# Conditioned two-layer expert feed-forward with low-rank adapters over 64 samples

A Trainium2 kernel in raw Bass, and a series of changes to it. Each change is traced through the code, then its result is given.

The vector engine first lists the adapters in use, and a loop over that plan folds each adapter's weights with `ag1` into `folded`, one unit of 128 rows at a time through a ring of four slots and two PSUM banks. The main pipeline then takes 32 tiles of two samples: the tensor engine mixes channels through `wc`, forms the base and routed low-rank products, turns the result and applies the second layer's adapters. Each fp32 operand of a product is split into a high and a low float32r part; the scalar engine writes the tiles' high parts, and the vector engine or GpSimd writes the low parts. Five engine streams run separately, with stages of neighbouring tiles interleaved. Only semaphore counts, mostly a fixed number per tile, order writers and readers across engines.

## The inputs

The reference program's inputs, by name, type and shape:

~~~text
x: float32 [64, 64, 1024]
itok_B_0_15: int32 [64]
itok_B_3_7: int32 [64]
L0_cond_weights: float32 [16, 64, 64]
L0_ffn_W_base: float32 [1024, 1024]
L0_ffn_b_base: float32 [1024]
L0_ffn_W_gate: float32 [8, 1024]
L0_ffn_A: float32 [8, 16, 1024]
L0_ffn_B: float32 [8, 1024, 16]
L1_cond_weight: float32 [8, 1024, 1024]
L1_ffn_A: float32 [8, 16, 1024]
L1_ffn_B: float32 [8, 1024, 16]
L1_ffn_Wr: float32 [8, 1024]
L1_ffn_br: float32 [8]
~~~

## The kernel

This version passes the check below.

~~~python
from contextlib import ExitStack
import concourse.bass as bass
from concourse import mybir
F32 = mybir.dt.float32
F32R = mybir.dt.float32r
I32 = mybir.dt.int32
U32 = mybir.dt.uint32
ALU = mybir.AluOpType
ACT = mybir.ActivationFunctionType
AX = mybir.AxisListType
P = 128
SAMPLES = 64
CH = 64
D = 1024
KC = D // P
TILES = SAMPLES * CH // P
CONDS = 16
EXPERTS = 8
RANK = 16
HR = EXPERTS * RANK
HG = HR + EXPERTS
NW = HG + D
GROUPS = [(0, 386), (386, 774), (774, NW)]
L1_SCALE = 16.0
RING = 4
UNITS = EXPERTS * KC
W0_PIECES = 10
W0_PIECE = KC * NW // W0_PIECES
TURN_AT = 3
BANKS = 2
def build(nc, x, cond_ids, adapter_ids, w_cond, w0, bias, b0, w1, ag1, b1, br, out):
    with ExitStack() as ctx:
        def sb(name, shape, dt):
            return ctx.enter_context(nc.sbuf_tensor(name, shape, dt))
        def ps(name):
            return ctx.enter_context(nc.psum_tensor(name, [P, 512], F32))
        def sem(name):
            return ctx.enter_context(nc.semaphore(name))
        w0_hi = sb("w0_hi", [P, KC * NW], F32R)
        w0_lo = sb("w0_lo", [P, KC * NW], F32R)
        b0_hi = sb("b0_hi", [P, D], F32R)
        b0_lo = sb("b0_lo", [P, D], F32R)
        b1_hi = sb("b1_hi", [P, D], F32R)
        b1_lo = sb("b1_lo", [P, D], F32R)
        folded = sb("folded", [P, EXPERTS, KC, HG], F32)
        cond_table = sb("cond_table", [P, CONDS, CH], F32)
        bias_rows = sb("bias_rows", [P, D], F32)
        br_rows = sb("br_rows", [P, EXPERTS], F32)
        ids = sb("ids", [1, 2 * SAMPLES], I32)
        identity = sb("identity", [P, P], F32)
        expert_no = sb("expert_no", [P, EXPERTS], F32)
        ring = sb("ring", [P, RING, D], F32)
        yT = sb("yT", [P, 2, 2, D], F32R)
        adapter = sb("adapter", [P, KC, 2, 2, HG], F32R)
        ag1_cut = adapter[:, :, 0, :, :]
        x_hi = sb("x_hi", [P, D], F32R)
        x_lo = sb("x_lo", [P, D], F32R)
        zero_cols = sb("zero_cols", [P, 1], F32)
        wait_col = sb("wait_col", [P, 1], F32)
        wc = sb("wc", [P, 2, P], F32R)
        y32 = sb("y32", [P, D], F32)
        x1T = sb("x1T", [P, KC, 2, 2, CH], F32R)
        scratch = folded[0:1, 0, :, :].rearrange("p k n -> p (k n)")
        EE = EXPERTS * EXPERTS
        asks = scratch[:, 0:EXPERTS * SAMPLES].rearrange("p (e s) -> p e s", e=EXPERTS)
        lower = scratch[:, 512:512 + EE].rearrange("p (e j) -> p e j", e=EXPERTS)
        pairs = scratch[:, 576:576 + EE].rearrange("p (j e) -> p j e", j=EXPERTS)
        ids_f = scratch[:, 640:640 + SAMPLES]
        used = scratch[:, 704:712]
        used_before = scratch[:, 712:720]
        used_no = scratch[:, 720:728]
        plan_f = scratch[:, 728:737]
        plan = sb("plan", [1, EXPERTS + 1], I32)
        hg = sb("hg", [P, HG], F32)
        max0 = sb("max0", [P, 1], F32)
        top8 = sb("top8", [P, 8], F32)
        top_at = sb("top_at", [P, 8], U32)
        top_no = sb("top_no", [P, 2], F32)
        neg_max0 = sb("neg_max0", [P, 1], F32)
        top_exp = sb("top_exp", [P, 2], F32)
        top_sum = sb("top_sum", [P, 1], F32)
        top_inv = sb("top_inv", [P, 1], F32)
        top_w = sb("top_w", [P, 2], F32)
        route_a = sb("route_a", [P, EXPERTS], F32)
        route_b = sb("route_b", [P, EXPERTS], F32)
        route = sb("route", [P, EXPERTS], F32)
        hw = sb("hw", [P, HR], F32)
        hwT_hi = sb("hwT_hi", [P, P], F32R)
        hwT_lo = sb("hwT_lo", [P, P], F32R)
        low_hi = sb("low_hi", [P, HG], F32)
        low_lo = sb("low_lo", [P, HG], F32)
        lg = sb("lg", [P, HG], F32)
        logits1 = sb("logits1", [P, EXPERTS], F32)
        max1 = sb("max1", [P, 1], F32)
        neg_max1 = sb("neg_max1", [P, 1], F32)
        exp1 = sb("exp1", [P, EXPERTS], F32)
        sum1 = sb("sum1", [P, 1], F32)
        inv1 = sb("inv1", [P, 1], F32)
        score = sb("score", [P, EXPERTS], F32)
        lw = sb("lw", [P, HR], F32)
        lwT_hi = sb("lwT_hi", [P, P], F32R)
        lwT_lo = sb("lwT_lo", [P, P], F32R)
        main_ps = [ps(f"main_ps{g}") for g in range(3)]
        turn_ps = [ps(f"turn_ps{b}") for b in range(2)]
        out_ps = [ps(f"out_ps{b}") for b in range(2)]
        low_ps = ps("low_ps")
        ag1_landed = sem("ag1_landed")
        ids_landed = sem("ids_landed")
        small_landed = sem("small_landed")
        bias_landed = sem("bias_landed")
        plan_step = sem("plan_step")
        unit_landed = [sem(f"unit_landed{s}") for s in range(RING)]
        side_landed = [sem(f"side_landed{s}") for s in range(2)]
        ag1_hi_done = sem("ag1_hi_done")
        ag1_lo_done = sem("ag1_lo_done")
        unit_hi = sem("unit_hi")
        unit_lo = sem("unit_lo")
        unit_done = sem("unit_done")
        unit_copied = sem("unit_copied")
        side_hi = sem("side_hi")
        side_lo = sem("side_lo")
        const_set = sem("const_set")
        expert_no_set = sem("expert_no_set")
        x_landed = [sem(f"x_landed{s}") for s in range(RING)]
        stored = [sem(f"stored{s}") for s in range(RING)]
        x_hi_done = sem("x_hi_done")
        x_lo_done = sem("x_lo_done")
        wc_hi_done = sem("wc_hi_done")
        wc_lo_done = sem("wc_lo_done")
        xb_done = sem("xb_done")
        yT_done = sem("yT_done")
        y_summed = sem("y_summed")
        yT_hi_done = sem("yT_hi_done")
        yT_lo_done = sem("yT_lo_done")
        hg_done = sem("hg_done")
        hg_copied = sem("hg_copied")
        route_step = sem("route_step")
        top_exp_done = sem("top_exp_done")
        hwT_done = sem("hwT_done")
        hwT_hi_done = sem("hwT_hi_done")
        hwT_lo_done = sem("hwT_lo_done")
        main_done = sem("main_done")
        x1_done = sem("x1_done")
        x1T_done = sem("x1T_done")
        x1T_hi_done = sem("x1T_hi_done")
        x1T_lo_done = sem("x1T_lo_done")
        adapter_hi_done = sem("adapter_hi_done")
        adapter_lo_done = sem("adapter_lo_done")
        low_done = sem("low_done")
        halves_summed = sem("halves_summed")
        lg_done = sem("lg_done")
        score_step = sem("score_step")
        exp1_done = sem("exp1_done")
        lwT_done = sem("lwT_done")
        lwT_hi_done = sem("lwT_hi_done")
        lwT_lo_done = sem("lwT_lo_done")
        out_done = sem("out_done")
        final_done = sem("final_done")
        PLAN_STEPS = 11
        ROUTE_STEPS = 11
        SCORE_STEPS = 7
        ag1_raw = folded[:, EXPERTS - 1, :, :]
        side_raw = [y32, bias_rows]
        sides = [(W0_PIECE, w0[:, n * W0_PIECE:(n + 1) * W0_PIECE],
                  w0_hi[:, n * W0_PIECE:(n + 1) * W0_PIECE], w0_lo[:, n * W0_PIECE:(n + 1) * W0_PIECE])
                 for n in range(W0_PIECES)]
        sides += [(D, b0, b0_hi[:, :], b0_lo[:, :]), (D, b1, b1_hi[:, :], b1_lo[:, :])]
        def adapters_in_use(eng):
            eng.wait_ge(plan_step, PLAN_STEPS)
            return eng.value_load(plan[0:1, EXPERTS:EXPERTS + 1], min_val=1, max_val=EXPERTS)
        def adapter_at(eng, n):
            return eng.value_load(plan[0:1, bass.ds(n, 1)], min_val=0, max_val=EXPERTS - 1)
        x1T_flat = x1T[:, :, :, :, :].rearrange("p k s h t -> p (k s h t)")
        unit_cut = [(yT[:, 0, 0, :], yT[:, 0, 1, :]), (yT[:, 1, 0, :], yT[:, 1, 1, :]),
                    (x_hi[:, :], x_lo[:, :]), (x1T_flat[:, 0:D], x1T_flat[:, D:2 * D])]
        w0_hi3 = w0_hi[:, :].rearrange("p (k n) -> p k n", k=KC)
        w0_lo3 = w0_lo[:, :].rearrange("p (k n) -> p k n", k=KC)
        def turned(b):
            return turn_ps[b][:, :].rearrange("p (k s t) -> p k s t", k=KC // 2, s=2)
        def x1T_part(b, part):
            return x1T[:, b * KC // 2:(b + 1) * KC // 2, :, part, :]
        block = ctx.enter_context(nc.Block())
        @block.sync
        def _(sp):
            sp.dma_start(ids[:, SAMPLES:], adapter_ids).then_inc(ids_landed, 16)
            sp.dma_start(ag1_raw.rearrange("p k n -> p (k n)"), ag1).then_inc(ag1_landed, 16)
            in_use = adapters_in_use(sp)
            with sp.Fori(0, in_use) as n:
                e = adapter_at(sp, n)
                for c in range(KC):
                    sp.wait_ge(unit_lo, KC * n + c + 1)
                    sp.dma_start(ring[:, c % RING, :], w1[bass.ds(KC * e + c, 1), :, :].rearrange("a p n -> (a p) n")
                                 ).then_inc(unit_landed[c % RING], 16)
            def load_x(q, r):
                s = r % RING
                sp.dma_start(ring[:, s, :], x[bass.ds(4 * q + r, 1), :, :].rearrange("a p n -> (a p) n")
                             ).then_inc(x_landed[s], 16)
            def store_out(q, r):
                s = r % RING
                sp.wait_ge(final_done, 8 * q + 2 * r + 2)
                sp.dma_start(out[bass.ds(4 * q + r, 1), :, :].rearrange("a p n -> (a p) n"), ring[:, s, :]
                             ).then_inc(stored[s], 16)
            for r in range(RING):
                sp.wait_ge(unit_lo, KC * in_use + r + 1)
                load_x(0, r)
            def iteration(q, r, last=False):
                store_out(q, r - 2)
                if not last:
                    sp.wait_ge(stored[(r - 2) % RING], 16 * q + 16 * ((r - 2) // RING + 1))
                    load_x(q, r + 2)
            with sp.Fori(0, (TILES - 4) // 4) as q:
                for r in range(2, 6):
                    iteration(q, r)
            for r in range(TILES - 2, TILES + 2):
                iteration(0, r, last=True)
            for s in range(RING):
                sp.wait_ge(stored[s], 16 * TILES // RING)
        @block.tensor
        def _(pe):
            def product(dst, st_hi, st_lo, mv_hi, mv_lo, start, stop):
                pe.matmul(dst, st_hi, mv_lo, start=start, stop=False, skip_group_check=True)
                pe.matmul(dst, st_lo, mv_hi, start=False, stop=False, skip_group_check=True)
                return pe.matmul(dst, st_hi, mv_hi, start=False, stop=stop, skip_group_check=True)
            in_use = adapters_in_use(pe)
            pe.wait_ge(ag1_lo_done, 1)
            with pe.Fori(0, in_use) as n:
                for c in range(KC):
                    pe.wait_ge(unit_lo, KC * n + c + 1 + RING)
                    pe.wait_ge(unit_copied, KC * n + c + 1)
                    for oc in range(KC):
                        for part in range(2):
                            mm = pe.matmul(main_ps[c % BANKS][:, 0:2 * HG],
                                           unit_cut[c % RING][part][:, oc * P:(oc + 1) * P],
                                           ag1_cut[:, oc, :, :].rearrange("p h n -> p (h n)"),
                                           start=(oc == 0 and part == 0), stop=(oc == KC - 1 and part == 1))
                    mm.then_inc(unit_done, 1)
            pe.wait_ge(unit_copied, KC * in_use + BANKS)
            pe.wait_ge(side_lo, len(sides))
            pe.wait_ge(const_set, 6)
            def make_yT(q, r, batch):
                later = not isinstance(q, int)
                if batch == 0:
                    pe.wait_ge(x_lo_done, 4 * q + r + 1)
                    pe.wait_ge(wc_lo_done, 8 * q + 2 * r + 2)
                    if r >= 3 or later:
                        pe.wait_ge(lg_done, 8 * q + 2 * (r - 3) + 2)
                for c in range(batch * KC // 2, (batch + 1) * KC // 2):
                    if batch == 1 and c % 2 == 0:
                        pe.wait_ge(y_summed, 16 * q + 4 * r + c // 2 - 1)
                    bank = turn_ps[c // 2 % 2]
                    at = c % 2 * 2 * P
                    pe.matmul(bank[:, at:at + 2 * P], x_hi[:, c * P:(c + 1) * P],
                              wc[:, :, :].rearrange("p h n -> p (h n)"),
                              start=True, stop=False, skip_group_check=True)
                    mm = pe.matmul(bank[:, at:at + P], x_lo[:, c * P:(c + 1) * P], wc[:, 0, :],
                                   start=False, stop=True, skip_group_check=True)
                    if c % 2 == 1:
                        mm.then_inc(yT_done, 1)
            def make_out(q, r):
                pe.wait_ge(lwT_lo_done, 4 * q + r + 1)
                for b in range(2):
                    mm = product(out_ps[b][:, :], lwT_hi[:, :], lwT_lo[:, :],
                                 b1_hi[:, b * 512:(b + 1) * 512], b1_lo[:, b * 512:(b + 1) * 512], True, True)
                    mm.then_inc(out_done, 1)
            def main(q, r, g, k0, k1):
                a, b = GROUPS[g]
                s = r % 2
                for k in range(k0, k1):
                    mm = product(main_ps[g][:, 0:b - a],
                                 yT[:, s, 0, k * P:(k + 1) * P], yT[:, s, 1, k * P:(k + 1) * P],
                                 w0_hi3[:, k, a:b], w0_lo3[:, k, a:b], k == 0, False)
                return mm
            def delta(g):
                a, b = GROUPS[g]
                a0 = max(a, HG)
                return product(main_ps[g][:, a0 - a:b - a], hwT_hi[:, :], hwT_lo[:, :],
                               b0_hi[:, a0 - HG:b - HG], b0_lo[:, a0 - HG:b - HG], False, True)
            def turn_x1(q, r):
                pe.wait_ge(x1_done, 12 * q + 3 * r + 3)
                for c in range(KC):
                    mm = pe.transpose(turn_ps[c // 4][:, (c % 4) * P:(c % 4 + 1) * P],
                                      ring[:, r % RING, c * P:(c + 1) * P], identity[:, :])
                    if c % 4 == 3:
                        mm.then_inc(x1T_done, 1)
            def make_low(q, r):
                pe.wait_ge(adapter_lo_done, 8 * q + 2 * r + 2)
                pe.wait_ge(x1T_lo_done, 8 * q + 2 * r + 2)
                for b, bank in enumerate((low_ps, turn_ps[0])):
                    for k in range(KC):
                        mm = pe.matmul(bank[:, 0:2 * HG], x1T[:, k, b, :, :].rearrange("p h n -> p (h n)"),
                                       adapter[:, k, b, :, :].rearrange("p h n -> p (h n)"),
                                       start=(k == 0), stop=(k == KC - 1))
                    mm.then_inc(low_done, 1)
            def iteration(q, r, l0=True, l1=True, l1_out=True, ahead=True):
                if l1_out:
                    make_out(q, r - 2)
                if ahead:
                    make_yT(q, r + 1, 0)
                first = isinstance(q, int) and r == 0
                if l0:
                    pe.wait_ge(yT_lo_done, 8 * q + 2 * r + 2)
                    if not first:
                        pe.wait_ge(x1_done, 12 * q + 3 * (r - 1) + 1)
                    main(q, r, 0, 0, KC).then_inc(hg_done, 1)
                if ahead:
                    make_yT(q, r + 1, 1)
                if l0:
                    if not first:
                        pe.wait_ge(x1_done, 12 * q + 3 * (r - 1) + 2)
                    main(q, r, 1, 0, TURN_AT)
                if l1:
                    if ahead:
                        pe.wait_ge(y_summed, 16 * q + 4 * (r + 1) + 4)
                    turn_x1(q, r - 1)
                if l0:
                    main(q, r, 1, TURN_AT, KC)
                if l1:
                    if r >= 2 or not isinstance(q, int):
                        pe.wait_ge(lwT_lo_done, 4 * q + r - 1)
                    make_low(q, r - 1)
                if l0:
                    pe.wait_ge(route_step, ROUTE_STEPS * (4 * q + r + 1))
                    if r >= 2 or not isinstance(q, int):
                        pe.wait_ge(final_done, 8 * q + 2 * (r - 2) + 1)
                    pe.transpose(out_ps[0][:, 0:P], hw[:, :], identity[:, :]).then_inc(hwT_done, 1)
                    if not first:
                        pe.wait_ge(x1_done, 12 * q + 3 * (r - 1) + 3)
                    main(q, r, 2, 0, KC)
                if l1:
                    pe.wait_ge(score_step, SCORE_STEPS * (4 * q + r))
                    pe.transpose(low_ps[:, 0:P], lw[:, :], identity[:, :]).then_inc(lwT_done, 1)
                if l0:
                    pe.wait_ge(hwT_lo_done, 4 * q + r + 1)
                    for g in range(3):
                        delta(g).then_inc(main_done, 1)
            make_yT(0, 0, 0)
            make_yT(0, 0, 1)
            pe.wait_ge(y_summed, 4)
            iteration(0, 0, l1=False, l1_out=False)
            iteration(0, 1, l1_out=False)
            with pe.Fori(0, (TILES - 4) // 4) as q:
                for r in range(2, 6):
                    iteration(q, r)
            iteration(0, TILES - 2)
            iteration(0, TILES - 1, ahead=False)
            iteration(0, TILES, l0=False, ahead=False)
            make_out(0, TILES - 1)
        @block.scalar
        def _(act):
            for half in range(2):
                act.dma_start(cond_table[half * CH:(half + 1) * CH, :, :], w_cond).then_inc(small_landed, 16)
            act.dma_start(br_rows[:, :], br.partition_broadcast(P)).then_inc(small_landed, 16)
            act.dma_start(ids[:, 0:SAMPLES], cond_ids).then_inc(small_landed, 16)
            act.wait_ge(ag1_landed, 16)
            act.copy(ag1_cut[:, :, 0, :], ag1_raw).then_inc(ag1_hi_done, 1)
            in_use = adapters_in_use(act)
            with act.Fori(0, in_use) as n:
                for c in range(KC):
                    act.wait_ge(unit_done, KC * n + c + 1)
                    act.wait_ge(unit_landed[c % RING], 32 * n + 16 * (c // RING + 1))
                    act.copy(unit_cut[c % RING][0], ring[:, c % RING, :]).then_inc(unit_hi, 1)
            act.wait_ge(small_landed, 64)
            act.wait_ge(ids_landed, 16)
            act.wait_ge(unit_done, KC * in_use + RING)
            def x_high(q, r):
                act.wait_ge(x_landed[r % RING], 16 * q + 16 * (r // RING + 1))
                if r >= 1 or not isinstance(q, int):
                    act.wait_ge(yT_done, 16 * q + 4 * r)
                act.copy(x_hi[:, :], ring[:, r % RING, :]).then_inc(x_hi_done, 1)
            def cond_high(q, r):
                if r >= 1 or not isinstance(q, int):
                    act.wait_ge(yT_done, 16 * q + 4 * r)
                for b in range(2):
                    c = act.value_load(ids[0:1, bass.ds(8 * q + 2 * r + b, 1)], min_val=0, max_val=CONDS - 1)
                    half = slice(b * CH, (b + 1) * CH)
                    act.copy(wc[half, 0, half], cond_table[half, bass.ds(c, 1), :].rearrange("p a n -> p (a n)")
                             ).then_inc(wc_hi_done, 1)
            def yT_high(q, r):
                if r >= 2 or not isinstance(q, int):
                    act.wait_ge(main_done, 12 * q + 3 * (r - 2) + 3)
                for b in range(2):
                    act.wait_ge(y_summed, 16 * q + 4 * r + 2 * b + 2)
                    act.copy(yT[:, r % 2, 0, b * 512:(b + 1) * 512], y32[:, b * 512:(b + 1) * 512]).then_inc(yT_hi_done, 1)
            def adapter_high(q, r):
                if r >= 1 or not isinstance(q, int):
                    act.wait_ge(low_done, 8 * q + 2 * r)
                for b in range(2):
                    e = act.value_load(ids[0:1, bass.ds(SAMPLES + 8 * q + 2 * r + b, 1)],
                                       min_val=0, max_val=EXPERTS - 1)
                    act.copy(adapter[:, :, b, 0, :],
                             folded[:, bass.ds(e, 1), :, :].rearrange("p a k n -> p (a k) n")
                             ).then_inc(adapter_hi_done, 1)
            def x1T_high(q, r):
                if r >= 1 or not isinstance(q, int):
                    act.wait_ge(low_done, 8 * q + 2 * r)
                for b in range(2):
                    act.wait_ge(x1T_done, 8 * q + 2 * r + b + 1)
                    act.copy(x1T_part(b, 0), turned(b)).then_inc(x1T_hi_done, 1)
            def top_exps(q, r):
                act.wait_ge(route_step, ROUTE_STEPS * (4 * q + r) + 3)
                act.activation(top_exp[:, :], top8[:, 0:2], ACT.Exp, bias=neg_max0[:, 0:1],
                               accum_out=top_sum[:, :]).then_inc(top_exp_done, 1)
            def score_exps(q, r):
                act.wait_ge(score_step, SCORE_STEPS * (4 * q + r) + 3)
                act.activation(exp1[:, :], logits1[:, :], ACT.Exp, bias=neg_max1[:, 0:1],
                               accum_out=sum1[:, :]).then_inc(exp1_done, 1)
            def hwT_high(q, r):
                act.wait_ge(hwT_done, 4 * q + r + 1)
                if r >= 1 or not isinstance(q, int):
                    act.wait_ge(main_done, 12 * q + 3 * r)
                act.copy(hwT_hi[:, :], out_ps[0][:, 0:P]).then_inc(hwT_hi_done, 1)
            def lwT_high(q, r):
                act.wait_ge(lwT_done, 4 * q + r + 1)
                if r >= 1 or not isinstance(q, int):
                    act.wait_ge(out_done, 8 * q + 2 * r)
                act.copy(lwT_hi[:, :], low_ps[:, 0:P]).then_inc(lwT_hi_done, 1)
            def iteration(q, r, l0=True, l1=True, ahead=True, ahead2=True):
                if ahead:
                    yT_high(q, r + 1)
                if l1:
                    x1T_high(q, r - 1)
                if l0:
                    top_exps(q, r)
                if ahead2:
                    x_high(q, r + 2)
                    cond_high(q, r + 2)
                if l0:
                    hwT_high(q, r)
                if l1:
                    score_exps(q, r - 1)
                if l0:
                    adapter_high(q, r)
                if l1:
                    lwT_high(q, r - 1)
            act.wait_ge(const_set, 6)
            x_high(0, 0)
            cond_high(0, 0)
            yT_high(0, 0)
            x_high(0, 1)
            cond_high(0, 1)
            iteration(0, 0, l1=False)
            iteration(0, 1)
            with act.Fori(0, (TILES - 4) // 4) as q:
                for r in range(2, 6):
                    iteration(q, r)
            iteration(0, TILES - 2, ahead2=False)
            iteration(0, TILES - 1, ahead=False, ahead2=False)
            iteration(0, TILES, l0=False, ahead=False, ahead2=False)
        @block.vector
        def _(dve):
            for e in range(EXPERTS):
                last = dve.memset(expert_no[:, e:e + 1], float(e))
            last.then_inc(expert_no_set, 1)
            dve.memset(top_sum[:, :], 0.0).then_inc(unit_lo, RING)
            dve.memset(top_inv[:, :], 0.0).then_inc(unit_done, RING)
            dve.memset(inv1[:, :], 0.0).then_inc(unit_copied, BANKS)
            def plan_after(instruction, step):
                instruction.then_inc(plan_step, 1)
                dve.wait_ge(plan_step, step)
            over_e = [1, EXPERTS, EXPERTS]
            e_rows = expert_no[0:1, :].unsqueeze(2).to_broadcast(over_e)
            e_cols = expert_no[0:1, :].unsqueeze(1).to_broadcast(over_e)
            dve.wait_ge(expert_no_set, 1)
            dve.wait_ge(ids_landed, 16)
            plan_after(dve.tensor_copy(ids_f[:, :], ids[:, SAMPLES:]), 1)
            plan_after(dve.tensor_tensor(asks[:, :, :], ids_f[:, :].unsqueeze(1).to_broadcast([1, EXPERTS, SAMPLES]),
                                         expert_no[0:1, :].unsqueeze(2).to_broadcast([1, EXPERTS, SAMPLES]),
                                         ALU.is_equal), 2)
            plan_after(dve.reduce_max(used[:, :], asks[:, :, :], AX.X), 3)
            plan_after(dve.tensor_tensor(lower[:, :, :], e_cols, e_rows, ALU.is_lt), 4)
            plan_after(dve.tensor_tensor(lower[:, :, :], lower[:, :, :],
                                         used[:, :].unsqueeze(1).to_broadcast(over_e), ALU.mult), 5)
            plan_after(dve.reduce_sum(used_before[:, :], lower[:, :, :], AX.X), 6)
            plan_after(dve.tensor_tensor(used_no[:, :], used[:, :], expert_no[0:1, :], ALU.mult), 7)
            plan_after(dve.tensor_tensor(pairs[:, :, :], used_before[:, :].unsqueeze(1).to_broadcast(over_e),
                                         e_rows, ALU.is_equal), 8)
            plan_after(dve.tensor_tensor(pairs[:, :, :], pairs[:, :, :],
                                         used_no[:, :].unsqueeze(1).to_broadcast(over_e), ALU.mult), 9)
            dve.reduce_sum(plan_f[:, 0:EXPERTS], pairs[:, :, :], AX.X)
            plan_after(dve.reduce_sum(plan_f[:, EXPERTS:], used[:, :], AX.X), 10)
            plan_after(dve.tensor_copy(plan[:, :], plan_f[:, :]), 11)
            dve.wait_ge(ag1_hi_done, 1)
            dve.tensor_tensor(ag1_cut[:, :, 1, :], ag1_raw, ag1_cut[:, :, 0, :], ALU.subtract
                              ).then_inc(ag1_lo_done, 1)
            def sum_unit(n, c, e):
                dve.wait_ge(unit_done, KC * n + c + 1 + RING)
                dve.reduce_sum(folded[:, bass.ds(e, 1), c, :].rearrange("p a n -> p (a n)"),
                               main_ps[c % BANKS][:, 0:2 * HG].rearrange("p (h n) -> p n h", h=2), AX.X
                               ).then_inc(unit_copied, 1)
            in_use = adapters_in_use(dve)
            with dve.Fori(0, in_use) as n:
                e = adapter_at(dve, n)
                for c in range(KC):
                    dve.wait_ge(unit_hi, KC * n + c + 1)
                    hi, lo = unit_cut[c % RING]
                    dve.tensor_tensor(lo, ring[:, c % RING, :], hi, ALU.subtract).then_inc(unit_lo, 1)
                    if c >= 1:
                        sum_unit(n, c - 1, e)
                sum_unit(n, KC - 1, e)
            dve.wait_ge(side_lo, len(sides))
            dve.wait_ge(small_landed, 64)
            dve.wait_ge(const_set, 6)
            def cond_low(q, r):
                for b in range(2):
                    dve.wait_ge(wc_hi_done, 8 * q + 2 * r + b + 1)
                    c = dve.value_load(ids[0:1, bass.ds(8 * q + 2 * r + b, 1)], min_val=0, max_val=CONDS - 1)
                    half = slice(b * CH, (b + 1) * CH)
                    dve.tensor_tensor(wc[half, 1, half],
                                      cond_table[half, bass.ds(c, 1), :].rearrange("p a n -> p (a n)"),
                                      wc[half, 0, half], ALU.subtract).then_inc(wc_lo_done, 1)
            def sum_y(q, r, batch):
                if r >= 1 or not isinstance(q, int):
                    dve.wait_ge(yT_lo_done, 8 * q + 2 * (r - 1) + batch + 1)
                for n in range(2):
                    pair = 2 * batch + n
                    bank = turn_ps[n][:, :].rearrange("p (c h n) -> p c n h", c=2, h=2)
                    dve.wait_ge(yT_done, 16 * q + 4 * r + pair + 1)
                    dve.reduce_sum(y32[:, pair * 2 * P:(pair + 1) * 2 * P].rearrange("p (c n) -> p c n", c=2),
                                   bank, AX.X).then_inc(y_summed, 1)
            def x1T_low(q, r):
                for b in range(2):
                    dve.wait_ge(x1T_hi_done, 8 * q + 2 * r + b + 1)
                    dve.tensor_tensor(x1T_part(b, 1), turned(b), x1T_part(b, 0), ALU.subtract
                                      ).then_inc(x1T_lo_done, 1)
            def final(q, r):
                for b in range(2):
                    row = ring[:, r % RING, b * 512:(b + 1) * 512]
                    dve.wait_ge(out_done, 8 * q + 2 * r + b + 1)
                    dve.tensor_tensor(row, row, out_ps[b][:, :], ALU.add).then_inc(final_done, 1)
            def copy_hg(q, r):
                dve.wait_ge(hg_done, 4 * q + r + 1)
                dve.tensor_copy(hg[:, :], main_ps[0][:, 0:HG]).then_inc(hg_copied, 1)
            def routing(q, r):
                def step(instruction, n):
                    instruction.then_inc(route_step, 1)
                def after(n):
                    dve.wait_ge(route_step, ROUTE_STEPS * (4 * q + r) + n)
                dve.wait_ge(hg_copied, 4 * q + r + 1)
                logits = hg[:, HR:HG]
                step(dve.reduce_max(max0[:, :], logits, AX.X), 1)
                step(dve.max(top8[:, :], logits), 2)
                after(2)
                step(dve.tensor_scalar(neg_max0[:, :], max0[:, :], -1.0, None, ALU.mult), 3)
                step(dve.max_index(top_at[:, :], top8[:, :], logits), 4)
                after(4)
                step(dve.tensor_copy(top_no[:, :], top_at[:, 0:2]), 5)
                dve.wait_ge(top_exp_done, 4 * q + r + 1)
                step(dve.reciprocal(top_inv[:, :], top_sum[:, :]), 6)
                after(6)
                step(dve.tensor_scalar(top_w[:, :], top_exp[:, :], top_inv[:, 0:1], None, ALU.mult), 7)
                after(7)
                step(dve.tensor_scalar(route_a[:, :], expert_no[:, :], top_no[:, 0:1], top_w[:, 0:1],
                                       ALU.is_equal, ALU.mult), 8)
                step(dve.tensor_scalar(route_b[:, :], expert_no[:, :], top_no[:, 1:2], top_w[:, 1:2],
                                       ALU.is_equal, ALU.mult), 9)
                after(9)
                step(dve.tensor_tensor(route[:, :], route_a[:, :], route_b[:, :], ALU.add), 10)
                after(10)
                if r >= 1 or not isinstance(q, int):
                    dve.wait_ge(hwT_done, 4 * q + r)
                step(dve.tensor_tensor(hw[:, :].rearrange("p (e k) -> p e k", k=RANK),
                                       hg[:, 0:HR].rearrange("p (e k) -> p e k", k=RANK),
                                       route[:, :].unsqueeze(2).to_broadcast([P, EXPERTS, RANK]),
                                       ALU.mult), 11)
            def sum_low(q, r, b):
                bank = (low_ps, turn_ps[0])[b]
                mine = slice(b * CH, (b + 1) * CH)
                dve.wait_ge(low_done, 8 * q + 2 * r + b + 1)
                for part, name in enumerate((low_hi, low_lo)):
                    rows = slice(part * CH, (part + 1) * CH)
                    dve.reduce_sum(name[mine, :], bank[rows, 0:2 * HG].rearrange("p (h n) -> p n h", h=2), AX.X
                                   ).then_inc(halves_summed, 1)
                dve.wait_ge(halves_summed, 16 * q + 4 * r + 2 * b + 2)
                dve.tensor_tensor(lg[mine, :], low_hi[mine, :], low_lo[mine, :], ALU.add).then_inc(lg_done, 1)
            def score_after(q, r, n):
                dve.wait_ge(score_step, SCORE_STEPS * (4 * q + r) + n)
            def score_logits(q, r):
                def after(n):
                    score_after(q, r, n)
                dve.wait_ge(lg_done, 8 * q + 2 * r + 2)
                dve.tensor_tensor(logits1[:, :], lg[:, HR:HG], br_rows[:, :], ALU.add).then_inc(score_step, 1)
                after(1)
                dve.reduce_max(max1[:, :], logits1[:, :], AX.X).then_inc(score_step, 1)
                after(2)
                dve.tensor_scalar(neg_max1[:, :], max1[:, :], -1.0, None, ALU.mult).then_inc(score_step, 1)
            def scoring(q, r):
                def after(n):
                    score_after(q, r, n)
                dve.wait_ge(exp1_done, 4 * q + r + 1)
                dve.reciprocal(inv1[:, :], sum1[:, :]).then_inc(score_step, 1)
                after(4)
                dve.tensor_scalar(score[:, :], exp1[:, :], inv1[:, 0:1], L1_SCALE,
                                  ALU.mult, ALU.mult).then_inc(score_step, 1)
                after(5)
                if r >= 1 or not isinstance(q, int):
                    dve.wait_ge(lwT_done, 4 * q + r)
                dve.tensor_tensor(lw[:, :].rearrange("p (e k) -> p e k", k=RANK),
                                  lg[:, 0:HR].rearrange("p (e k) -> p e k", k=RANK),
                                  score[:, :].unsqueeze(2).to_broadcast([P, EXPERTS, RANK]),
                                  ALU.mult).then_inc(score_step, 2)
            def hwT_low(q, r):
                dve.wait_ge(hwT_hi_done, 4 * q + r + 1)
                dve.tensor_tensor(hwT_lo[:, :], out_ps[0][:, 0:P], hwT_hi[:, :], ALU.subtract
                                  ).then_inc(hwT_lo_done, 1)
            def lwT_low(q, r):
                dve.wait_ge(lwT_hi_done, 4 * q + r + 1)
                dve.tensor_tensor(lwT_lo[:, :], low_ps[:, 0:P], lwT_hi[:, :], ALU.subtract
                                  ).then_inc(lwT_lo_done, 1)
            def add_base(q, r, g):
                a, b = GROUPS[g]
                a0 = max(a, HG)
                row = ring[:, r % RING, a0 - HG:b - HG]
                dve.tensor_tensor(row, row, main_ps[g][:, a0 - a:b - a], ALU.add).then_inc(x1_done, 1)
            def iteration(q, r, l0=True, l1=True, l1_out=True, ahead=True, ahead2=True):
                if l1_out:
                    final(q, r - 2)
                if ahead:
                    sum_y(q, r + 1, 0)
                if l0:
                    copy_hg(q, r)
                if ahead:
                    sum_y(q, r + 1, 1)
                if l1:
                    x1T_low(q, r - 1)
                if l0:
                    routing(q, r)
                if ahead2:
                    cond_low(q, r + 2)
                if l1:
                    sum_low(q, r - 1, 0)
                    sum_low(q, r - 1, 1)
                if l1:
                    score_logits(q, r - 1)
                if l0:
                    hwT_low(q, r)
                if l1:
                    scoring(q, r - 1)
                    lwT_low(q, r - 1)
                if l0:
                    dve.wait_ge(xb_done, 4 * q + r + 1)
                    for g in range(3):
                        dve.wait_ge(main_done, 12 * q + 3 * r + g + 1)
                        add_base(q, r, g)
            cond_low(0, 0)
            sum_y(0, 0, 0)
            sum_y(0, 0, 1)
            cond_low(0, 1)
            iteration(0, 0, l1=False, l1_out=False)
            iteration(0, 1, l1_out=False)
            with dve.Fori(0, (TILES - 4) // 4) as q:
                for r in range(2, 6):
                    iteration(q, r)
            iteration(0, TILES - 2, ahead2=False)
            iteration(0, TILES - 1, ahead=False, ahead2=False)
            iteration(0, TILES, l0=False, ahead=False, ahead2=False)
            final(0, TILES - 1)
        @block.gpsimd
        def _(pool):
            pool.memset(identity[:, :], 0.0).then_inc(const_set, 1)
            pool.memset(wc[:, :, :].bitcast(F32), 0.0).then_inc(const_set, 2)
            pool.memset(zero_cols[:, :], 0.0).then_inc(const_set, 1)
            pool.wait_ge(const_set, 4)
            pool.affine_select(out=identity[:, :], in_=identity[:, :], compare_op=ALU.not_equal, fill=1.0,
                               base=0, pattern=[[-1, P]], channel_multiplier=1).then_inc(const_set, 2)
            def load_side(n):
                width, src, _, _ = sides[n]
                pool.dma_start(side_raw[n % 2][:, 0:width], src).then_inc(side_landed[n % 2], 16)
            load_side(0)
            load_side(1)
            for n, (width, _, hi, lo) in enumerate(sides):
                raw = side_raw[n % 2][:, 0:width]
                pool.wait_ge(side_landed[n % 2], 16 * (n // 2 + 1))
                pool.tensor_copy(hi, raw).then_inc(side_hi, 1)
                pool.wait_ge(side_hi, n + 1)
                pool.tensor_tensor(lo, raw, hi, ALU.subtract).then_inc(side_lo, 1)
                if n + 2 < len(sides):
                    pool.wait_ge(side_lo, n + 1)
                    load_side(n + 2)
            pool.wait_ge(side_lo, len(sides))
            pool.dma_start(bias_rows[:, :], bias.partition_broadcast(P)).then_inc(bias_landed, 16)
            pool.wait_ge(bias_landed, 16)
            pool.wait_ge(small_landed, 64)
            pool.wait_ge(ids_landed, 16)
            def x_low(q, r):
                pool.wait_ge(x_hi_done, 4 * q + r + 1)
                row = ring[:, r % RING, :]
                pool.tensor_tensor(x_lo[:, :], row, x_hi[:, :], ALU.subtract).then_inc(x_lo_done, 1)
                pool.wait_ge(x_lo_done, 4 * q + r + 1)
                pool.tensor_tensor(row, row, bias_rows[:, :], ALU.add).then_inc(xb_done, 1)
            def adapter_low(q, r):
                if r >= 1 or not isinstance(q, int):
                    pool.wait_ge(adapter_lo_done, 8 * q + 2 * r)
                pool.wait_ge(adapter_hi_done, 8 * q + 2 * r + 2)
                pool.tensor_tensor(wait_col[:, :], zero_cols[:, :], zero_cols[:, :], ALU.add)
                for b in range(2):
                    e = pool.value_load(ids[0:1, bass.ds(SAMPLES + 8 * q + 2 * r + b, 1)],
                                        min_val=0, max_val=EXPERTS - 1)
                    pool.tensor_tensor(adapter[:, :, b, 1, :],
                                       folded[:, bass.ds(e, 1), :, :].rearrange("p a k n -> p (a k) n"),
                                       adapter[:, :, b, 0, :], ALU.subtract).then_inc(adapter_lo_done, 1)
            def yT_low(q, r):
                if r >= 2 or not isinstance(q, int):
                    pool.wait_ge(main_done, 12 * q + 3 * (r - 2) + 3)
                for b in range(2):
                    cols = slice(b * 512, (b + 1) * 512)
                    pool.wait_ge(yT_hi_done, 8 * q + 2 * r + b + 1)
                    pool.tensor_tensor(yT[:, r % 2, 1, cols], y32[:, cols], yT[:, r % 2, 0, cols], ALU.subtract
                                       ).then_inc(yT_lo_done, 1)
            def iteration(q, r, ahead=True, ahead2=True):
                if ahead:
                    yT_low(q, r + 1)
                if ahead2:
                    x_low(q, r + 2)
                adapter_low(q, r)
            x_low(0, 0)
            yT_low(0, 0)
            x_low(0, 1)
            iteration(0, 0)
            iteration(0, 1)
            with pool.Fori(0, (TILES - 4) // 4) as q:
                for r in range(2, 6):
                    iteration(q, r)
            iteration(0, TILES - 2, ahead2=False)
            iteration(0, TILES - 1, ahead=False, ahead2=False)
def kernel(**inputs):
    import numpy as np
    import concourse.bacc as bacc
    from concourse.bass_utils import run_bass_kernel_spmd
    def get(name):
        return np.asarray(inputs[name])
    def chunked(a, columns):
        return a.reshape(KC, P, columns).transpose(1, 0, 2).reshape(P, KC * columns)
    w0 = np.concatenate([get("L0_ffn_A").reshape(HR, D), get("L0_ffn_W_gate"), get("L0_ffn_W_base")], axis=0)
    ag1 = np.concatenate([get("L1_ffn_A").reshape(HR, D), get("L1_ffn_Wr")], axis=0)
    w1 = get("L1_cond_weight").reshape(EXPERTS, KC, P, KC, P).transpose(0, 3, 2, 1, 4).reshape(UNITS, P, D)
    arrays = {
        "x": get("x").reshape(TILES, P, D),
        "cond_ids": get("itok_B_0_15").reshape(1, SAMPLES),
        "adapter_ids": get("itok_B_3_7").reshape(1, SAMPLES),
        "w_cond": get("L0_cond_weights").transpose(1, 0, 2),
        "w0": chunked(w0.T, NW),
        "bias": get("L0_ffn_b_base"),
        "b0": get("L0_ffn_B").transpose(0, 2, 1).reshape(HR, D),
        "w1": w1,
        "ag1": chunked(ag1.T, HG),
        "b1": get("L1_ffn_B").transpose(0, 2, 1).reshape(HR, D),
        "br": get("L1_ffn_br"),
    }
    nc = bacc.Bacc("TRN2", target_bir_lowering=False, num_devices=1)
    args = []
    feed = {}
    for name, a in arrays.items():
        a = np.ascontiguousarray(a)
        feed["in_" + name] = a
        args.append(nc.dram_tensor("in_" + name, a.shape, mybir.dt.from_np(a.dtype), kind="ExternalInput").ap())
    out = nc.dram_tensor("out", (TILES, P, D), F32, kind="ExternalOutput").ap()
    build(nc, *args, out)
    result = run_bass_kernel_spmd(nc, [feed], core_ids=[0])
    return result.results[0]["out"].reshape(SAMPLES, CH, D)
~~~

## The check

Each version is built for the chip and then run in the instruction-level simulator with its race detector on. The run must end, and the outputs must be finite and agree with the reference within bounds. A version can fail by a data race (a PSUM bank conflict among them), a semaphore race, a deadlock, NaN or inf, wrong values, a read of memory that it has not written, or a refusal by the build. The simulator fills memory that was never written with NaN and refuses most reads of bytes that still belong to an earlier tile.

## Change 1, to the kernel above

This one passes the check and is taken as given; a later change starts from it.

~~~diff
--- before.py
+++ after.py
@@ -57,6 +57,7 @@
         x_lo = sb("x_lo", [P, D], F32R)
         zero_cols = sb("zero_cols", [P, 1], F32)
         wait_col = sb("wait_col", [P, 1], F32)
+        wc_raw = sb("wc_raw", [P, CH], F32)
         wc = sb("wc", [P, 2, P], F32R)
         y32 = sb("y32", [P, D], F32)
         x1T = sb("x1T", [P, KC, 2, 2, CH], F32R)
@@ -117,6 +118,7 @@
         unit_lo = sem("unit_lo")
         unit_done = sem("unit_done")
         unit_copied = sem("unit_copied")
+        filler_done = sem("filler_done")
         side_hi = sem("side_hi")
         side_lo = sem("side_lo")
         const_set = sem("const_set")
@@ -125,6 +127,7 @@
         stored = [sem(f"stored{s}") for s in range(RING)]
         x_hi_done = sem("x_hi_done")
         x_lo_done = sem("x_lo_done")
+        wc_raw_done = sem("wc_raw_done")
         wc_hi_done = sem("wc_hi_done")
         wc_lo_done = sem("wc_lo_done")
         xb_done = sem("xb_done")
@@ -171,8 +174,8 @@
         def adapter_at(eng, n):
             return eng.value_load(plan[0:1, bass.ds(n, 1)], min_val=0, max_val=EXPERTS - 1)
         x1T_flat = x1T[:, :, :, :, :].rearrange("p k s h t -> p (k s h t)")
-        unit_cut = [(yT[:, 0, 0, :], yT[:, 0, 1, :]), (yT[:, 1, 0, :], yT[:, 1, 1, :]),
-                    (x_hi[:, :], x_lo[:, :]), (x1T_flat[:, 0:D], x1T_flat[:, D:2 * D])]
+        unit_cut = [(x_hi[:, :], x_lo[:, :]), (yT[:, 0, 0, :], yT[:, 0, 1, :]),
+                    (yT[:, 1, 0, :], yT[:, 1, 1, :]), (x1T_flat[:, 0:D], x1T_flat[:, D:2 * D])]
         w0_hi3 = w0_hi[:, :].rearrange("p (k n) -> p k n", k=KC)
         w0_lo3 = w0_lo[:, :].rearrange("p (k n) -> p k n", k=KC)
         def turned(b):
@@ -223,6 +226,9 @@
                 return pe.matmul(dst, st_hi, mv_hi, start=False, stop=stop, skip_group_check=True)
             in_use = adapters_in_use(pe)
             pe.wait_ge(ag1_lo_done, 1)
+            pe.matmul(main_ps[BANKS - 1][:, 0:2 * HG], ag1_cut[:, 0, 0, 0:P],
+                      ag1_cut[:, 0, :, :].rearrange("p h n -> p (h n)"), start=True, stop=True
+                      ).then_inc(filler_done, 1)
             with pe.Fori(0, in_use) as n:
                 for c in range(KC):
                     pe.wait_ge(unit_lo, KC * n + c + 1 + RING)
~~~

## Change 2, on top of change 1

~~~diff
--- before.py
+++ after.py
@@ -367,20 +367,27 @@
                     act.copy(unit_cut[c % RING][0], ring[:, c % RING, :]).then_inc(unit_hi, 1)
             act.wait_ge(small_landed, 64)
             act.wait_ge(ids_landed, 16)
-            act.wait_ge(unit_done, KC * in_use + RING)
+            act.wait_ge(unit_done, KC * in_use + RING - (RING - 1))
             def x_high(q, r):
                 act.wait_ge(x_landed[r % RING], 16 * q + 16 * (r // RING + 1))
                 if r >= 1 or not isinstance(q, int):
                     act.wait_ge(yT_done, 16 * q + 4 * r)
                 act.copy(x_hi[:, :], ring[:, r % RING, :]).then_inc(x_hi_done, 1)
-            def cond_high(q, r):
+            def cond_nos(q, r):
+                return [act.value_load(ids[0:1, bass.ds(8 * q + 2 * r + b, 1)], min_val=0, max_val=CONDS - 1)
+                        for b in range(2)]
+            def cond_high(q, r, nos):
                 if r >= 1 or not isinstance(q, int):
                     act.wait_ge(yT_done, 16 * q + 4 * r)
-                for b in range(2):
-                    c = act.value_load(ids[0:1, bass.ds(8 * q + 2 * r + b, 1)], min_val=0, max_val=CONDS - 1)
+                    act.wait_ge(wc_lo_done, 8 * q + 2 * r)
+                for b, no in enumerate(nos):
                     half = slice(b * CH, (b + 1) * CH)
-                    act.copy(wc[half, 0, half], cond_table[half, bass.ds(c, 1), :].rearrange("p a n -> p (a n)")
-                             ).then_inc(wc_hi_done, 1)
+                    act.copy(wc_raw[half, :], cond_table[half, bass.ds(no, 1), :].rearrange("p a n -> p (a n)")
+                             ).then_inc(wc_raw_done, 1)
+                act.wait_ge(wc_raw_done, 8 * q + 2 * r + 2)
+                for b in range(2):
+                    half = slice(b * CH, (b + 1) * CH)
+                    act.copy(wc[half, 0, half], wc_raw[half, :]).then_inc(wc_hi_done, 1)
             def yT_high(q, r):
                 if r >= 2 or not isinstance(q, int):
                     act.wait_ge(main_done, 12 * q + 3 * (r - 2) + 3)
@@ -421,6 +428,8 @@
                     act.wait_ge(out_done, 8 * q + 2 * r)
                 act.copy(lwT_hi[:, :], low_ps[:, 0:P]).then_inc(lwT_hi_done, 1)
             def iteration(q, r, l0=True, l1=True, ahead=True, ahead2=True):
+                if ahead2:
+                    nos = cond_nos(q, r + 2)
                 if ahead:
                     yT_high(q, r + 1)
                 if l1:
@@ -429,21 +438,22 @@
                     top_exps(q, r)
                 if ahead2:
                     x_high(q, r + 2)
-                    cond_high(q, r + 2)
+                    cond_high(q, r + 2, nos)
                 if l0:
                     hwT_high(q, r)
+                if l0 and not ahead:
+                    adapter_high(q, r)
                 if l1:
                     score_exps(q, r - 1)
-                if l0:
+                    lwT_high(q, r - 1)
+                if l0 and ahead:
                     adapter_high(q, r)
-                if l1:
-                    lwT_high(q, r - 1)
             act.wait_ge(const_set, 6)
             x_high(0, 0)
-            cond_high(0, 0)
+            cond_high(0, 0, cond_nos(0, 0))
             yT_high(0, 0)
             x_high(0, 1)
-            cond_high(0, 1)
+            cond_high(0, 1, cond_nos(0, 1))
             iteration(0, 0, l1=False)
             iteration(0, 1)
             with act.Fori(0, (TILES - 4) // 4) as q:
@@ -459,7 +469,7 @@
             last.then_inc(expert_no_set, 1)
             dve.memset(top_sum[:, :], 0.0).then_inc(unit_lo, RING)
             dve.memset(top_inv[:, :], 0.0).then_inc(unit_done, RING)
-            dve.memset(inv1[:, :], 0.0).then_inc(unit_copied, BANKS)
+            dve.memset(inv1[:, :], 0.0).then_inc(unit_copied, BANKS - 1)
             def plan_after(instruction, step):
                 instruction.then_inc(plan_step, 1)
                 dve.wait_ge(plan_step, step)
@@ -490,19 +500,27 @@
                               ).then_inc(ag1_lo_done, 1)
             def sum_unit(n, c, e):
                 dve.wait_ge(unit_done, KC * n + c + 1 + RING)
-                dve.reduce_sum(folded[:, bass.ds(e, 1), c, :].rearrange("p a n -> p (a n)"),
+                dve.reduce_sum(folded[:, bass.ds(e, 1), c % KC, :].rearrange("p a n -> p (a n)"),
                                main_ps[c % BANKS][:, 0:2 * HG].rearrange("p (h n) -> p n h", h=2), AX.X
                                ).then_inc(unit_copied, 1)
             in_use = adapters_in_use(dve)
+            adapter_reg = dve.alloc_register("adapter_reg")
+            dve.reg_load(adapter_reg, plan[0:1, 0:1])
+            dve.wait_ge(filler_done, 1)
             with dve.Fori(0, in_use) as n:
-                e = adapter_at(dve, n)
                 for c in range(KC):
                     dve.wait_ge(unit_hi, KC * n + c + 1)
                     hi, lo = unit_cut[c % RING]
                     dve.tensor_tensor(lo, ring[:, c % RING, :], hi, ALU.subtract).then_inc(unit_lo, 1)
-                    if c >= 1:
+                    if c == 0:
+                        e = dve.snap(adapter_reg, min_val=0, max_val=EXPERTS - 1)
+                        sum_unit(n, -1, e)
+                        dve.reg_load(adapter_reg, plan[0:1, bass.ds(n, 1)])
+                        e = dve.snap(adapter_reg, min_val=0, max_val=EXPERTS - 1)
+                    else:
                         sum_unit(n, c - 1, e)
-                sum_unit(n, KC - 1, e)
+            e = dve.snap(adapter_reg, min_val=0, max_val=EXPERTS - 1)
+            sum_unit(in_use, -1, e)
             dve.wait_ge(side_lo, len(sides))
             dve.wait_ge(small_landed, 64)
             dve.wait_ge(const_set, 6)
@@ -641,6 +659,9 @@
                     hwT_low(q, r)
                 if l1:
                     scoring(q, r - 1)
+                if ahead2:
+                    cond_low(q, r + 2)
+                if l1:
                     lwT_low(q, r - 1)
                 if l0:
                     dve.wait_ge(xb_done, 4 * q + r + 1)
@@ -676,7 +697,7 @@
             for n, (width, _, hi, lo) in enumerate(sides):
                 raw = side_raw[n % 2][:, 0:width]
                 pool.wait_ge(side_landed[n % 2], 16 * (n // 2 + 1))
-                pool.tensor_copy(hi, raw).then_inc(side_hi, 1)
+                pool.tensor_tensor(hi, raw, zero_cols[:, :].to_broadcast([P, width]), ALU.add).then_inc(side_hi, 1)
                 pool.wait_ge(side_hi, n + 1)
                 pool.tensor_tensor(lo, raw, hi, ALU.subtract).then_inc(side_lo, 1)
                 if n + 2 < len(sides):
~~~

The change defers each adapter's last sum_unit, lowers the unit_done wait and unit_copied seed, stages wc_raw, reorders scalar work, adds a cond_low call after scoring, and forms hi by adding zero_cols. Two things are to be checked: whether unit_copied and e pair every main_ps bank with its folded slice, and whether each wc_lo_done target proves that its tile's low part of wc is final.

`unit_copied` starts at 1. `sum_unit(0, -1, e)` reads bank 1 after `filler_done`, and its content is later overwritten in slice 7 of `plan[0]`. Unit u waits for u + 1, so u sums are done: that first one and those of units 0 to u - 2, the last user of bank u % 2. At c = 0 `e` still holds the previous trip's adapter, and the sum after the loop takes the last. Banks and slices pair.

`cond_low(q, r + 2)` stands after `routing` and again after `scoring`. In `iteration(0, 0, l1=False, l1_out=False)` the vector order is `routing`, `cond_low(0, 2)`, `hwT_low`, `cond_low(0, 2)`. The second call rewrites `wc[half, 1, half]`. Its wait, `wc_hi_done` at 5, is already met. The `hwT_hi_done` wait leads back to `route_step` 11, hence only to the `hw` product ahead of the first call. Nothing orders the two writes: a data race.

Equal values make that pair harmless on a chip. But tile 2 now counts 5 to 8, so `make_yT` for tile 3, reached later, finds its target 8 met too early.

Verdict: it fails with a data race.

Result: the version failed with a data race.

~~~text
RaceCondition: Single-core race (core 0)
WRITE(wc) without proper synchronization with prior op WRITE(wc) which is DVE instruction #130, but this WRITE is only synchronized with DVE instructions through #129.
Prior Instruction I-3109 : DVE TensorTensor out=[dt.float32r@wc_set+128:[[256, 64], [1, 64]]] in=[dt.float32@cond_table_set:R[DVE_tmp_3114][[1024, 64], [1, 64]], dt.float32r@wc_set:[[256, 64], [1, 64]]] op=AluOpType.subtract  update:S[wc_lo_done]++1
Current Instruction I-3147 : DVE TensorTensor out=[dt.float32r@wc_set+128:[[256, 64], [1, 64]]] in=[dt.float32@cond_table_set:R[DVE_tmp_3152][[1024, 64], [1, 64]], dt.float32r@wc_set:[[256, 64], [1, 64]]] op=AluOpType.subtract  update:S[wc_lo_done]++1
~~~

## Change 3, to the kernel above

~~~diff
--- before.py
+++ after.py
@@ -60,16 +60,14 @@
         wc = sb("wc", [P, 2, P], F32R)
         y32 = sb("y32", [P, D], F32)
         x1T = sb("x1T", [P, KC, 2, 2, CH], F32R)
-        scratch = folded[0:1, 0, :, :].rearrange("p k n -> p (k n)")
-        EE = EXPERTS * EXPERTS
-        asks = scratch[:, 0:EXPERTS * SAMPLES].rearrange("p (e s) -> p e s", e=EXPERTS)
-        lower = scratch[:, 512:512 + EE].rearrange("p (e j) -> p e j", e=EXPERTS)
-        pairs = scratch[:, 576:576 + EE].rearrange("p (j e) -> p j e", j=EXPERTS)
-        ids_f = scratch[:, 640:640 + SAMPLES]
-        used = scratch[:, 704:712]
-        used_before = scratch[:, 712:720]
-        used_no = scratch[:, 720:728]
-        plan_f = scratch[:, 728:737]
+        ids_f = sb("ids_f", [1, SAMPLES], F32)
+        asks = sb("asks", [1, EXPERTS, SAMPLES], F32)
+        used = sb("used", [1, EXPERTS], F32)
+        lower = sb("lower", [1, EXPERTS, EXPERTS], F32)
+        pairs = sb("pairs", [1, EXPERTS, EXPERTS], F32)
+        used_before = sb("used_before", [1, EXPERTS], F32)
+        used_no = sb("used_no", [1, EXPERTS], F32)
+        plan_f = sb("plan_f", [1, EXPERTS + 1], F32)
         plan = sb("plan", [1, EXPERTS + 1], I32)
         hg = sb("hg", [P, HG], F32)
         max0 = sb("max0", [P, 1], F32)
@@ -120,7 +118,6 @@
         side_hi = sem("side_hi")
         side_lo = sem("side_lo")
         const_set = sem("const_set")
-        expert_no_set = sem("expert_no_set")
         x_landed = [sem(f"x_landed{s}") for s in range(RING)]
         stored = [sem(f"stored{s}") for s in range(RING)]
         x_hi_done = sem("x_hi_done")
@@ -236,7 +233,7 @@
                     mm.then_inc(unit_done, 1)
             pe.wait_ge(unit_copied, KC * in_use + BANKS)
             pe.wait_ge(side_lo, len(sides))
-            pe.wait_ge(const_set, 6)
+            pe.wait_ge(const_set, 7)
             def make_yT(q, r, batch):
                 later = not isinstance(q, int)
                 if batch == 0:
@@ -432,7 +429,7 @@
                     adapter_high(q, r)
                 if l1:
                     lwT_high(q, r - 1)
-            act.wait_ge(const_set, 6)
+            act.wait_ge(const_set, 7)
             x_high(0, 0)
             cond_high(0, 0)
             yT_high(0, 0)
@@ -450,7 +447,7 @@
         def _(dve):
             for e in range(EXPERTS):
                 last = dve.memset(expert_no[:, e:e + 1], float(e))
-            last.then_inc(expert_no_set, 1)
+            last.then_inc(const_set, 1)
             dve.memset(top_sum[:, :], 0.0).then_inc(unit_lo, RING)
             dve.memset(top_inv[:, :], 0.0).then_inc(unit_done, RING)
             dve.memset(inv1[:, :], 0.0).then_inc(unit_copied, BANKS)
@@ -460,7 +457,7 @@
             over_e = [1, EXPERTS, EXPERTS]
             e_rows = expert_no[0:1, :].unsqueeze(2).to_broadcast(over_e)
             e_cols = expert_no[0:1, :].unsqueeze(1).to_broadcast(over_e)
-            dve.wait_ge(expert_no_set, 1)
+            dve.wait_ge(const_set, 1)
             dve.wait_ge(ids_landed, 16)
             plan_after(dve.tensor_copy(ids_f[:, :], ids[:, SAMPLES:]), 1)
             plan_after(dve.tensor_tensor(asks[:, :, :], ids_f[:, :].unsqueeze(1).to_broadcast([1, EXPERTS, SAMPLES]),
@@ -499,7 +496,7 @@
                 sum_unit(n, KC - 1, e)
             dve.wait_ge(side_lo, len(sides))
             dve.wait_ge(small_landed, 64)
-            dve.wait_ge(const_set, 6)
+            dve.wait_ge(const_set, 7)
             def cond_low(q, r):
                 for b in range(2):
                     dve.wait_ge(wc_hi_done, 8 * q + 2 * r + b + 1)
@@ -659,7 +656,7 @@
             pool.memset(identity[:, :], 0.0).then_inc(const_set, 1)
             pool.memset(wc[:, :, :].bitcast(F32), 0.0).then_inc(const_set, 2)
             pool.memset(zero_cols[:, :], 0.0).then_inc(const_set, 1)
-            pool.wait_ge(const_set, 4)
+            pool.wait_ge(const_set, 5)
             pool.affine_select(out=identity[:, :], in_=identity[:, :], compare_op=ALU.not_equal, fill=1.0,
                                base=0, pattern=[[-1, P]], channel_multiplier=1).then_inc(const_set, 2)
             def load_side(n):
~~~

The change gives the planning arrays their own SBUF tensors instead of slices of folded, drops expert_no_set, and counts the expert_no memsets on const_set with raised thresholds. Two things are to be checked: whether all SBUF tensors together still fit in a partition's usable bytes, and whether the vector engine's wait for const_set at 1 proves that expert_no is written.

A one-row tensor still reserves its bytes on all 128 partitions. The new ones need 256 for `ids_f`, 2,048 for `asks`, 256 each for `lower` and `pairs`, 32 each for `used`, `used_before` and `used_no`, and 36 for `plan_f`: 2,948 bytes where slices of `folded` cost nothing. The Trainium skill ("SBUF — State Buffer") leaves about 208 KiB usable per partition, 212,992 bytes.

The other tensors hold 212,004 bytes, so the sum of 214,952 exceeds the space. Rounded up to 32 bytes each, the tensors from `w0_hi` through `low_hi` take 212,512 bytes. `low_lo` then asks for 544 more, which makes 213,056. The allocation of `low_lo` cannot be met, and the build stops there.

`dve.wait_ge(const_set, 1)` is a second fault. The Pool's `identity` memset alone raises `const_set` to 1, so the wait does not prove the vector engine's `expert_no` memsets. Thresholds 5 and 7 do need every increment, 1 + 2 + 1 + 1 and then 2. The allocation fails first, because every `sb` call precedes the block that would emit these waits.

Verdict: the build refuses it.

Result: the version was refused by the build.

~~~text
AssertionError: ran out of SBUF while allocating tensor low_lo (dt.float32[128, 136]); need 544B, have 320B (base=229024, top=229344)
  line 754, in kernel: build(nc, *args, out)
  line 89, in build: low_lo = sb("low_lo", [P, HG], F32)
  line 34, in sb: return ctx.enter_context(nc.sbuf_tensor(name, shape, dt))
~~~

## Change 4, to the kernel above

~~~diff
--- before.py
+++ after.py
@@ -57,6 +57,7 @@
         x_lo = sb("x_lo", [P, D], F32R)
         zero_cols = sb("zero_cols", [P, 1], F32)
         wait_col = sb("wait_col", [P, 1], F32)
+        wc_raw = sb("wc_raw", [P, CH], F32)
         wc = sb("wc", [P, 2, P], F32R)
         y32 = sb("y32", [P, D], F32)
         x1T = sb("x1T", [P, KC, 2, 2, CH], F32R)
@@ -125,6 +126,7 @@
         stored = [sem(f"stored{s}") for s in range(RING)]
         x_hi_done = sem("x_hi_done")
         x_lo_done = sem("x_lo_done")
+        wc_raw_done = sem("wc_raw_done")
         wc_hi_done = sem("wc_hi_done")
         wc_lo_done = sem("wc_lo_done")
         xb_done = sem("xb_done")
@@ -367,14 +369,21 @@
                 if r >= 1 or not isinstance(q, int):
                     act.wait_ge(yT_done, 16 * q + 4 * r)
                 act.copy(x_hi[:, :], ring[:, r % RING, :]).then_inc(x_hi_done, 1)
-            def cond_high(q, r):
+            def cond_nos(q, r):
+                return [act.value_load(ids[0:1, bass.ds(8 * q + 2 * r + b, 1)], min_val=0, max_val=CONDS - 1)
+                        for b in range(2)]
+            def cond_high(q, r, nos):
                 if r >= 1 or not isinstance(q, int):
                     act.wait_ge(yT_done, 16 * q + 4 * r)
-                for b in range(2):
-                    c = act.value_load(ids[0:1, bass.ds(8 * q + 2 * r + b, 1)], min_val=0, max_val=CONDS - 1)
+                    act.wait_ge(wc_lo_done, 8 * q + 2 * r)
+                for b, no in enumerate(nos):
                     half = slice(b * CH, (b + 1) * CH)
-                    act.copy(wc[half, 0, half], cond_table[half, bass.ds(c, 1), :].rearrange("p a n -> p (a n)")
-                             ).then_inc(wc_hi_done, 1)
+                    act.copy(wc_raw[half, :], cond_table[half, bass.ds(no, 1), :].rearrange("p a n -> p (a n)")
+                             ).then_inc(wc_raw_done, 1)
+                act.wait_ge(wc_raw_done, 8 * q + 2 * r + 2)
+                for b in range(2):
+                    half = slice(b * CH, (b + 1) * CH)
+                    act.copy(wc[half, 0, half], wc_raw[half, :]).then_inc(wc_hi_done, 1)
             def yT_high(q, r):
                 if r >= 2 or not isinstance(q, int):
                     act.wait_ge(main_done, 12 * q + 3 * (r - 2) + 3)
@@ -415,6 +424,8 @@
                     act.wait_ge(out_done, 8 * q + 2 * r)
                 act.copy(lwT_hi[:, :], low_ps[:, 0:P]).then_inc(lwT_hi_done, 1)
             def iteration(q, r, l0=True, l1=True, ahead=True, ahead2=True):
+                if ahead2:
+                    nos = cond_nos(q, r + 2)
                 if ahead:
                     yT_high(q, r + 1)
                 if l1:
@@ -423,21 +434,21 @@
                     top_exps(q, r)
                 if ahead2:
                     x_high(q, r + 2)
-                    cond_high(q, r + 2)
+                    cond_high(q, r + 2, nos)
                 if l0:
                     hwT_high(q, r)
                 if l1:
                     score_exps(q, r - 1)
+                if l1:
+                    lwT_high(q, r - 1)
                 if l0:
                     adapter_high(q, r)
-                if l1:
-                    lwT_high(q, r - 1)
             act.wait_ge(const_set, 6)
             x_high(0, 0)
-            cond_high(0, 0)
+            cond_high(0, 0, cond_nos(0, 0))
             yT_high(0, 0)
             x_high(0, 1)
-            cond_high(0, 1)
+            cond_high(0, 1, cond_nos(0, 1))
             iteration(0, 0, l1=False)
             iteration(0, 1)
             with act.Fori(0, (TILES - 4) // 4) as q:
@@ -503,11 +514,9 @@
             def cond_low(q, r):
                 for b in range(2):
                     dve.wait_ge(wc_hi_done, 8 * q + 2 * r + b + 1)
-                    c = dve.value_load(ids[0:1, bass.ds(8 * q + 2 * r + b, 1)], min_val=0, max_val=CONDS - 1)
                     half = slice(b * CH, (b + 1) * CH)
-                    dve.tensor_tensor(wc[half, 1, half],
-                                      cond_table[half, bass.ds(c, 1), :].rearrange("p a n -> p (a n)"),
-                                      wc[half, 0, half], ALU.subtract).then_inc(wc_lo_done, 1)
+                    dve.tensor_tensor(wc[half, 1, half], wc_raw[half, :], wc[half, 0, half], ALU.subtract
+                                      ).then_inc(wc_lo_done, 1)
             def sum_y(q, r, batch):
                 if r >= 1 or not isinstance(q, int):
                     dve.wait_ge(yT_lo_done, 8 * q + 2 * (r - 1) + batch + 1)
@@ -624,17 +633,18 @@
                     x1T_low(q, r - 1)
                 if l0:
                     routing(q, r)
+                if l1:
+                    sum_low(q, r - 1, 0)
+                    sum_low(q, r - 1, 1)
+                if l1:
+                    score_logits(q, r - 1)
+                if l0:
+                    hwT_low(q, r)
+                if l1:
+                    scoring(q, r - 1)
                 if ahead2:
                     cond_low(q, r + 2)
                 if l1:
-                    sum_low(q, r - 1, 0)
-                    sum_low(q, r - 1, 1)
-                if l1:
-                    score_logits(q, r - 1)
-                if l0:
-                    hwT_low(q, r)
-                if l1:
-                    scoring(q, r - 1)
                     lwT_low(q, r - 1)
                 if l0:
                     dve.wait_ge(xb_done, 4 * q + r + 1)
@@ -670,7 +680,7 @@
             for n, (width, _, hi, lo) in enumerate(sides):
                 raw = side_raw[n % 2][:, 0:width]
                 pool.wait_ge(side_landed[n % 2], 16 * (n // 2 + 1))
-                pool.tensor_copy(hi, raw).then_inc(side_hi, 1)
+                pool.tensor_tensor(hi, raw, zero_cols[:, :].to_broadcast([P, width]), ALU.add).then_inc(side_hi, 1)
                 pool.wait_ge(side_hi, n + 1)
                 pool.tensor_tensor(lo, raw, hi, ALU.subtract).then_inc(side_lo, 1)
                 if n + 2 < len(sides):
~~~

The change stages condition weights through wc_raw, loads their numbers earlier, moves cond_low after scoring and lwT_high before adapter_high, and forms hi of each side piece by adding zero_cols. Two things are to be checked: whether wc_raw is rewritten only after cond_low has read the previous tile's rows, and whether the new orders on the scalar and vector engines leave no circular wait.

`cond_high` for tile t waits for `wc_lo_done` at `8 * q + 2 * r`, which is 2t. `cond_low` runs once per tile and adds 1 per half, so 2t means both halves of every earlier tile are subtracted. Only then is `wc_raw` rewritten. `wc_raw_done` at 2t + 2 precedes the copies into `wc`, and `cond_low` waits for `wc_hi_done` behind them. `yT_done` at 4t also shows that the tensor engine has finished with the old `wc`. Reads and rewrites alternate.

In iteration r, `cond_high(q, r + 2, nos)` needs `cond_low` of tile r + 1, from the previous vector iteration, and `make_yT` of tile r + 1, whose `y_summed` waits are fed by `sum_y` ahead of `cond_low`. So `cond_low` waits for nothing queued behind it, and what waits for it, `make_yT` of tile r + 2 and `cond_high` of tile r + 3, comes in the next iteration.

`lwT_high(q, r - 1)` needs `lwT_done`. The tensor engine gives it after `score_step` from `scoring`, which needs `score_exps`, earlier in the scalar order. `make_low(q, r - 1)` uses tile r - 1's adapter, copied in the previous iteration, so `adapter_high(q, r)` can follow. No circle closes. `pool.wait_ge(const_set, 4)` covers `zero_cols` before the side loop adds it.

Verdict: it passes the check.

Result: the version passed the check.
